# A change to a kernel

A Trainium2 kernel in Tile. Each change is traced through the code before it is run; then its result is given, and at the end why.

## The inputs

From the reference program:

~~~python
kernel_name = 'mk_rec_standalone_d1_rec_5a0562'
def setup_inputs(seed: int = 0):
    np.random.seed(seed)
    _w = jnp.asarray
    def _rec_inputs():
        import jax
        import jax.numpy as jnp
        _rk = jax.random.key(seed)
        r_x = -0.000520686 + 1.00062 * jax.random.normal(jax.random.fold_in(_rk, 1), (1024, 64, 16), jnp.float32)
        return r_x
    r_x = _rec_inputs()
    def _L0_rec_setup():
        import jax, jax.numpy as jnp
        import numpy as np
        B, F, E = (2048, 64, 16)
        CROSS = [128, 128, 128]
        def _cin_forward(x, Ws, bs, fc_w, fc_b, split_half=True):
            x0 = x
            h = x
            xs = []
            n = len(Ws)
            for i in range(n):
                z = jnp.einsum('bfe,bge->bfge', x0, h)
                Bn, f0, fh, e = z.shape
                z = z.reshape(Bn, f0 * fh, e)
                y = jnp.einsum('oc,bce->boe', Ws[i], z) + bs[i][None, :, None]
                if split_half and i != n - 1:
                    half = y.shape[1] // 2
                    x_i, h = (y[:, :half, :], y[:, half:, :])
                else:
                    x_i, h = (y, y)
                xs.append(x_i)
            pooled = jnp.sum(jnp.concatenate(xs, axis=1), axis=2)
            return pooled @ fc_w.T + fc_b
        key = jax.random.key(seed)
        ks = jax.random.split(key, 16)
        x = jax.random.normal(ks[0], (B, F, E), dtype=jnp.float32)
        prev = F
        ws, bs = ([], [])
        fc_in = 0
        for i, out_ch in enumerate(CROSS):
            in_ch = F * prev
            s = 1.0 / np.sqrt(in_ch)
            ws.append(jax.random.uniform(ks[1 + 2 * i], (out_ch, in_ch), jnp.float32, -s, s))
            bs.append(jax.random.uniform(ks[2 + 2 * i], (out_ch,), jnp.float32, -s, s))
            if i != len(CROSS) - 1:
                out_ch //= 2
            prev = out_ch
            fc_in += prev
        sfc = 1.0 / np.sqrt(fc_in)
        fc_w = jax.random.uniform(ks[10], (1, fc_in), jnp.float32, -sfc, sfc)
        fc_b = jax.random.uniform(ks[11], (1,), jnp.float32, -sfc, sfc)
        return {'x': x, 'W0': ws[0], 'b0': bs[0], 'W1': ws[1], 'b1': bs[1], 'W2': ws[2], 'b2': bs[2], 'fc_w': fc_w, 'fc_b': fc_b}
    _L0_rec_all = _L0_rec_setup()
    _L0_rec_in = {k: v for k, v in _L0_rec_all.items() if k in ('W0', 'b0', 'W1', 'b1', 'W2', 'b2', 'fc_w', 'fc_b', )}
    del _L0_rec_all
    return {
        "r_x": r_x,
        "L0_rec_W0": _L0_rec_in["W0"],
        "L0_rec_b0": _L0_rec_in["b0"],
        "L0_rec_W1": _L0_rec_in["W1"],
        "L0_rec_b1": _L0_rec_in["b1"],
        "L0_rec_W2": _L0_rec_in["W2"],
        "L0_rec_b2": _L0_rec_in["b2"],
        "L0_rec_fc_w": _L0_rec_in["fc_w"],
        "L0_rec_fc_b": _L0_rec_in["fc_b"],
    }
~~~

## The kernel

This version passes the check below.

~~~python
from contextlib import ExitStack
import concourse.bass as bass
import concourse.tile as tile
from concourse import mybir
from concourse._compat import with_exitstack
F32 = mybir.dt.float32
AF = mybir.ActivationFunctionType
ALU = mybir.AluOpType
AX = mybir.AxisListType
F = 64
E = 16
B = 1024
CB = 32
N = CB * E
H2 = N // 2
NCH = B // CB
NI = 4
NJ = 4
NT = NI * NJ
XR = 128 + NI
EXT = 96
HEAD = [2, 3, 0, 1]
NF = len(HEAD)
KEPT = HEAD[-2:]
NV = 200
FIRST = 4
SQ = slice(96, 128)
@with_exitstack
def cin_kernel(ctx, tc, xra, xrb, wh, w0r, w1h, w2t, wx1, wx0, vec, out):
    nc = tc.nc
    ctx.enter_context(tc.manual_schedule())
    const = ctx.enter_context(tc.tile_pool(name="const", bufs=1))
    setup = ctx.enter_context(tc.tile_pool(name="setup", bufs=1))
    xp = ctx.enter_context(tc.tile_pool(name="xp", bufs=3))
    zp = ctx.enter_context(tc.tile_pool(name="zp", bufs=12))
    sp = ctx.enter_context(tc.tile_pool(name="sp", bufs=2))
    ps = ctx.enter_context(tc.tile_pool(name="ps", bufs=2, space=bass.MemoryType.PSUM))
    dr = ctx.enter_context(tc.tile_pool(name="dr", bufs=1, space=bass.MemoryType.DRAM))
    halves = [slice(0, F), slice(F, 128)]
    def const_tile(name, shape):
        return const.tile(shape, F32, tag=name, name=name)
    def z_tile(name):
        return zp.tile([128, NI, N], F32, tag="z", name=name)
    def flat_tile(name):
        return z_tile(name).rearrange("p i n -> p (i n)")
    def set_tile(name):
        return setup.tile([128, NI * N], F32, tag="set", name=name)
    vs = const_tile("vs", [128, NV])
    nc.scalar.dma_start(out=vs, in_=vec)
    fc2, bh1, bh2 = vs[:, 0:1], vs[:, 1:2], vs[0:64, 2:3]
    bcol, fcol, fcb = vs[:, 3:5], vs[:, 5:7], vs[:, 7:8]
    w0ds, fcr = vs[:, 8:72], vs[:, 72:200]
    fv2 = const_tile("fv2", [128, 32])
    nc.scalar.copy(fv2, fc2.to_broadcast([128, 32]))
    v0w = const_tile("v0w", [128, 2, F])
    v1w = const_tile("v1w", [128, 2, F])
    misc = ps.tile([128, N], F32, tag="acc", name="misc", bufs=4)
    zeros = nc.const_aps.tensor(0.0, [128, 128])
    for n in (128,) * 6 + (64,):
        nc.tensor.matmul(misc[:, 0:n], zeros, zeros[:, 0:n], start=True, stop=True)
    shift = const_tile("shift", [128, 96])
    nc.gpsimd.memset(shift, 0.0)
    for base in (0, 64, -64):
        nc.gpsimd.affine_select(
            out=shift, in_=shift, compare_op=ALU.not_equal, fill=1.0, base=base,
            pattern=[[-1, 96]], channel_multiplier=1,
        )
    ones = const_tile("ones", [128, 2])
    nc.gpsimd.memset(ones, 0.0)
    nc.gpsimd.memset(ones[0:64, 0:1], 1.0)
    nc.gpsimd.memset(ones[64:128, 1:2], 1.0)
    w_all = const_tile("w_all", [128, NT, 192])
    w_sq = const_tile("w_sq", [128, 192])
    res = const_tile("res", [128, 128])
    xas, xbs, xxs, xrs, sqs = {}, {}, {}, {}, {}
    def load_xa(c, at=slice(0, NI)):
        if c not in xas or at.start == 0:
            xas[c] = xp.tile([128, NI, N], F32, tag="xa", name=f"xa_{c}")
        nc.sync.dma_start(
            out=xas[c][:, at, :],
            in_=bass.AP(
                tensor=xra.tensor, offset=c * XR * N + at.start * N,
                ap=[[N, 128], [1, (at.stop - at.start) * N]],
            ),
        )
    def load_xb(c, first=NJ):
        xb = xp.tile([128, NJ, N], F32, tag="xb", name=f"xb_{c}")
        for at in (slice(0, first), slice(first, NJ)):
            if at.start < NJ:
                nc.sync.dma_start(out=xb[:, at, :], in_=xrb[c, :, at, :])
        xbs[c] = [xb[:, j, :] for j in range(NJ)]
    def load_shared(first):
        xr = xrs[first] = sp.tile([128, 2, N], F32, tag="xr", name=f"xr_{first}")
        for k in (first // 2, first // 2 + 1):
            xxs[k] = sp.tile([128, N], F32, tag="xx", name=f"xx_{k}", bufs=4)
        for n in range(4):
            c = first + n
            nc.sync.dma_start(
                out=xr[32 * n : 32 * n + 32],
                in_=bass.AP(
                    tensor=xra.tensor, offset=c * XR * N, ap=[[N, 32], [32 * N, 2], [1, N]]
                ),
            )
            nc.sync.dma_start(out=xxs[c // 2][halves[c % 2]], in_=xra[c, 0:F])
        sqs[first] = sp.tile([128, N], F32, tag="sq", name=f"sq_{first}")
        nc.scalar.activation(sqs[first], xr[:, 0, :], AF.Square)
    def load_chunk(c):
        load_xa(c)
        load_xb(c)
    c0, c1, c2, c3 = HEAD
    w0t = z_tile("w0t")
    w2s = [flat_tile(f"w2_{k}") for k in range(2)]
    w1s = set_tile("w1s")
    load_xa(c0, slice(0, 1))
    load_xa(c0, slice(1, 4))
    nc.sync.dma_start(out=w0t[:, 0, :], in_=wh)
    load_xa(c1, slice(0, 1))
    nc.sync.dma_start(out=w0t[:, 1:NJ, :], in_=w0r)
    load_xa(c1, slice(1, 4))
    w0s = [w0t[:, j, :].rearrange("p (i v g) -> p i v g", v=2, g=F) for j in range(NJ)]
    xb_gps = xp.tile([128, NJ, N], F32, tag="xb", name="xb_gps")
    for k in range(2):
        nc.sync.dma_start(out=w2s[k], in_=w2t[k])
    nc.sync.dma_start(out=w1s, in_=w1h)
    load_xa(c2)
    load_xb(c2, 1)
    def shifted(c, j, tag):
        xbs.setdefault(c, {})[j] = ps.tile(
            [128, N], F32, tag=tag, name=f"xp_{c}_{j}", bufs=4 if tag == "acc" else 2
        )
    def shift_pair(c, js):
        for r, j in enumerate(js):
            for h in range(2):
                at = 4 * (j + 1) + 16 * h
                nc.tensor.matmul(
                    xbs[c][j][halves[h]], shift[halves[r], at : at + F],
                    xas[c][halves[r], 0, :], start=True, stop=True,
                )
    for j, tag in enumerate(("y", "y", "set", "acc")):
        shifted(c0, j, tag)
    shift_pair(c0, (0, 1))
    shift_pair(c0, (2, 3))
    acc = const_tile("acc", [128, 2, NCH // 2, CB])
    hb = const_tile("hb", [128, NF // 2, N])
    accs, uus, zs, ys, parts = {}, {}, {}, {}, {}
    def new_acc(c, n=N, tag="acc"):
        if c == NCH - 1:
            parts[c] = [
                (ps.tile([128, H2], F32, tag=tag, name=f"acc_{c}_{n}", bufs=bufs), cols)
                for n, (tag, bufs, cols) in enumerate(
                    (("acc", 4, slice(0, H2)), ("set", 2, slice(H2, N)))
                )
            ]
            return
        accs[c] = ps.tile([128, n], F32, tag=tag, name=f"acc_{c}", bufs=4 if tag == "acc" else 2)
    def product(c, j, first=0, last=NI, engine=nc.vector):
        if first == 0:
            zs[c, j] = z_tile(f"z_{c}_{j}")
        at = slice(first, last)
        engine.tensor_tensor(
            zs[c, j][:, at, :], xas[c][:, at, :],
            xbs[c][j].unsqueeze(1).to_broadcast([128, last - first, N]), ALU.mult,
        )
        if j == NJ - 1:
            nc.scalar.activation(zs[c, j][SQ, 0, :], xas[c][SQ, 0, :], AF.Square)
    def w_cols(c):
        return slice(64, 192) if c % 2 else slice(0, 128)
    def tiles(j):
        return (1, 2, 3, 0) if j == NJ - 1 else range(NI)
    def pieces(c):
        return parts[c] if c in parts else [(accs[c], slice(0, N))]
    def contract(c, j, piece=0):
        acc_c, cols = pieces(c)[piece]
        for i in tiles(j):
            t = j * NI + i
            nc.tensor.matmul(
                acc_c, w_all[:, t, w_cols(c)], zs[c, j][:, i, cols],
                start=(t == 0 and c % 4 < 2), stop=(t == NT - NI and c % 4 >= 2),
            )
    def contract_shared(first):
        chunks = range(first, first + 4)
        ends = chunks if first == 0 else chunks[:2]
        for k in (first // 2, first // 2 + 1):
            ys[k] = ps.tile([128, N], F32, tag="y", name=f"y_{k}")
        groups = {c: slice(32 * (c % 4), 32 * (c % 4) + 32) for c in chunks}
        for m in range(2):
            for c, at in groups.items():
                n, xr = c % 2, xrs[first][groups[c], m]
                for acc_c, cols in pieces(c):
                    nc.tensor.matmul(
                        acc_c[halves[1 - n]], v1w[at, m], xr[:, cols],
                        start=(m == 0 and c not in ends), stop=False,
                        tile_position=(at.start, 64 * (1 - n)),
                    )
                nc.tensor.matmul(
                    ys[c // 2][halves[n]], v0w[at, m], xr, start=(m == 0), stop=(m == 1),
                    tile_position=(at.start, 64 * n),
                )
        for c, at in groups.items():
            for acc_c, cols in pieces(c):
                for n in range(2):
                    h = n == c % 2
                    nc.tensor.matmul(
                        acc_c[halves[n]], w_sq[at, w_cols(c)][:, 64 * n : 64 * n + 64],
                        sqs[first][at, cols], start=h and (first == 0 or c not in ends),
                        stop=(c in ends), tile_position=(at.start, 64 * n),
                    )
    def half_contract(c, *js, last=None):
        for j in js:
            for i in tiles(j):
                t = j * NI + i
                for n in range(2):
                    nc.tensor.matmul(
                        accs[c][halves[n]], w_all[:, t, 0:64],
                        zs[c, j][:, i, n * H2 : (n + 1) * H2],
                        start=(t == 0), stop=(j == last and i == tiles(j)[-1]),
                    )
    def keep_h1(c):
        for n in range(2):
            nc.scalar.activation(
                hb[halves[c % 2], c // 2, n * H2 : (n + 1) * H2], accs[c][halves[n]],
                AF.Identity, bias=bh1[halves[n]],
            )
    def head_q(k, j):
        for i in tiles(j):
            t = j * NI + i
            for c in (2 * k, 2 * k + 1):
                nc.tensor.matmul(
                    accs[c][halves[1 - c % 2]], w_all[:, t, 64:128], zs[c, j][:, i, :],
                    start=(t == 0), stop=False,
                )
    def uu_tile(k):
        if k not in uus:
            uus[k] = sp.tile([128, 2, N], F32, tag="uu", name=f"uu_{k}")
        return uus[k]
    def factors(c, which=slice(0, 1)):
        uu = uu_tile(c // 2)[halves[c % 2], 0, :]
        h = halves[c % 2]
        for acc_c, cols in pieces(c)[which]:
            q = sp.tile([128, N], F32, tag="q", name=f"q_{c}_{cols.start}")
            nc.scalar.copy(q[h, cols], acc_c[64 - h.start : 128 - h.start])
            if c in HEAD:
                hc = hb[h, c // 2, :]
                nc.vector.tensor_tensor(hc, acc_c[h], hc, ALU.add)
                nc.vector.tensor_tensor(uu, hc, q[h], ALU.mult)
                continue
            nc.vector.scalar_tensor_tensor(
                uu[:, cols], acc_c[h], bh1[h], q[h, cols], ALU.add, ALU.mult
            )
    def x_v0x(k):
        nc.vector.scalar_tensor_tensor(uu_tile(k)[:, 1, :], ys[k], cx, xxs[k], ALU.add, ALU.mult)
    def sums(k, rows=slice(0, 128), of=slice(0, 2), half=slice(0, CB)):
        nc.vector.tensor_reduce(
            acc[rows, of, k, half],
            uus[k][rows, of, E * half.start : E * half.stop].rearrange("p k (b e) -> p k b e", e=E),
            AX.X,
            ALU.add,
        )
    def h1_weights(j, other=None):
        nc.vector.tensor_tensor(
            w_all[:, j * NI : (j + 1) * NI, 0:64], w0s[j][:, :, 0, :],
            w0s[j][:, :, 1, :] if other is None else other, ALU.add,
        )
    new_acc(c0, H2)
    nc.scalar.copy(xb_gps[:, 0, :], xbs[c0][1])
    xbs[c0][1] = xb_gps[:, 0, :]
    for i in (0, 2):
        product(c0, 1, i, i + 2, engine=nc.gpsimd)
    w0p = ps.tile([128, 2, NI, F], F32, tag="set", name="w0p")
    w0q = misc.rearrange("p (j i g) -> p j i g", i=NI, g=F)
    w0o = [w0p[:, 0], w0p[:, 1], w0q[:, 0], w0q[:, 1]]
    product(c0, 0, 0, 1)
    product(c0, 0, 1, 2)
    nc.scalar.copy(w0o[0], w0s[0][:, :, 1, :])
    h1_weights(0, w0o[0])
    product(c0, 0, 2, NI)
    nc.scalar.copy(w0o[1], w0s[1][:, :, 1, :])
    product(c0, 2, 0, 2)
    h1_weights(1, w0o[1])
    product(c0, 2, 2, NI)
    for j in (2, 3):
        nc.scalar.copy(w0o[j], w0s[j][:, :, 1, :])
    nc.vector.memset(w0o[3][SQ, 0, :], 0.0)
    for j in (2, 3):
        h1_weights(j, w0o[j])
    half_contract(c0, 0)
    for j, tag in ((0, "y"), (3, "acc"), (1, "y"), (2, "set")):
        shifted(c1, j, tag)
    shift_pair(c1, (0, 3))
    half_contract(c0, 1)
    shift_pair(c1, (1, 2))
    new_acc(c1, H2)
    nc.scalar.copy(xb_gps[:, 1, :], xbs[c1][3])
    xbs[c1][3] = xb_gps[:, 1, :]
    product(c0, 3)
    load_chunk(c3)
    half_contract(c0, 2, 3, last=3)
    keep_h1(c0)
    for j in range(NJ - 1):
        product(c1, j)
    product(c1, NJ - 1, engine=nc.gpsimd)
    v2r = flat_tile("v2r")[:, 0:1024].rearrange("p (n c) -> p n c", n=2)
    v2t = res[:, 0:F]
    for n in range(2):
        pv = ps.tile([128, 512], F32, tag=("set", "y")[n], name=f"pv2_{n}")
        for k in range(4):
            nc.tensor.matmul(
                pv[32 * k : 32 * k + 32], fv2, w2s[n][:, k * 512 : (k + 1) * 512],
                start=True, stop=True,
                tile_position=(0, 32 * k),
            )
        nc.vector.transpose(v2r[:, n, :], pv)
    v2q = v2r.rearrange("p n (s r) -> p (n s) r", r=32)[:, :, 0]
    for h in range(2):
        at = slice(32 * h, 32 * h + 32)
        nc.vector.tensor_copy(v2t[halves[h], at], v2q[halves[h]])
        nc.scalar.copy(v2t[halves[1 - h], at], v2q[halves[h]])
    half_contract(c1, 0, 3, 1)
    m_sb = z_tile("m_sb")
    pms = [
        ps.tile([128, N], F32, tag=tag, name=f"pm_{m}", bufs=4 if tag == "acc" else 2)
        for m, tag in enumerate(("acc", "set", "y", "y"))
    ]
    for m in (0, 1):
        for n in range(2):
            for h in range(2):
                nc.tensor.matmul(
                    pms[m + 2 * n][halves[h ^ n]], v2t[halves[h]],
                    w1s[halves[h], (m + 2 * n) * N : (m + 2 * n + 1) * N], start=True, stop=True,
                )
    cx = const_tile("cx", [128, 1])
    pcx = ps.tile([128, 1], F32, tag="acc", name="pcx", bufs=4)
    for to in halves:
        nc.tensor.matmul(pcx[to], v2t[0:64], bh2, start=True, stop=True)
    xb2 = ps.tile([128, N], F32, tag="set", name=f"xp_{c2}_{NJ - 1}")
    nc.scalar.copy(xb2, xbs[c2][NJ - 1])
    xbs[c2][NJ - 1] = xb2
    for m in (0, 2, 1, 3):
        nc.scalar.copy(m_sb[:, m, :], pms[m])
    half_contract(c1, 2, last=2)
    md = dr.tile([EXT, EXT, F], F32, tag="md", name="md")
    row = EXT * F
    def m_ap(f1, f2, dims):
        return bass.AP(tensor=md.tensor, offset=md.offset + f1 * row + f2 * F, ap=dims)
    m_rows = m_sb.rearrange("p m c -> p (m c)")
    for half, queue in enumerate((nc.sync, nc.scalar)):
        queue.dma_start(
            out=m_ap(0, 32 * half, [[row, F], [1, 32 * F]]), in_=m_rows[halves[half]]
        )
    nc.sync.dma_start(out=m_ap(64, 32, [[row, 32], [1, 32 * F]]), in_=m_rows[64:96])
    nc.sync.dma_start(out=m_ap(32, 64, [[row, 32], [1, 32 * F]]), in_=m_rows[32:64])
    nc.sync.dma_start(out=m_ap(64, 64, [[row, 32], [1, 4 * F]]), in_=m_rows[0:32, 0 : 4 * F])
    nc.sync.dma_start(
        out=m_ap(64, 68, [[row, 4], [4 * F, 7], [1, 4 * F]]),
        in_=m_rows[0:4, 4 * F :].rearrange("p (k c) -> p k c", c=4 * F),
    )
    for j in (0, 1):
        xb3 = ps.tile([128, N], F32, tag="y", name=f"xp_{c3}_{j}")
        nc.scalar.copy(xb3, xbs[c3][j])
        xbs[c3][j] = xb3
    nc.scalar.copy(cx, pcx)
    keep_h1(c1)
    new_acc(c2, H2)
    for j in range(NJ):
        product(c2, j)
    product(c3, NJ - 1, engine=nc.gpsimd)
    half_contract(c2, *range(NJ), last=3)
    ms = set_tile("ms").rearrange("p (v t g) -> p v t g", v=2, g=F)
    def skewed(f1, f2, dims):
        at = len(dims) - 2
        return m_ap(f1, f2, dims[:at] + [[row + F, F]] + dims[at:])
    queues = (nc.sync, nc.scalar)
    def read_columns(j, queue, half):
        queue.dma_start(
            out=ms[halves[half], 1, j * NI : (j + 1) * NI],
            in_=skewed(0, 16 * half + 4 * (j + 1), [[row, NI], [1, F]]),
        )
    def read_rows(js, queue, half):
        queue.dma_start(
            out=ms[halves[half], 0].rearrange("p (j i) g -> p j (i g)", i=NI)[:, js],
            in_=skewed(
                16 * half + 4 * (js.start + 1), 0, [[4 * row, js.stop - js.start], [1, NI * F]]
            ),
        )
    for half, queue in enumerate(queues):
        read_rows(slice(0, 1), queue, half)
        read_columns(0, queue, half)
        read_rows(slice(1, NJ), queue, half)
    new_acc(c3, H2)
    for j in range(NJ - 1):
        product(c3, j)
    keep_h1(c2)
    half_contract(c3, 0, 3, 1, 2, last=2)
    for j in range(1, NJ):
        for half in range(2):
            read_columns(j, nc.scalar if half and j == 2 else nc.sync, half)
    dg = res[:, F:128]
    nc.sync.dma_start(out=dg[SQ], in_=m_ap(32, 32, [[row + F, 32], [1, F]]))
    nc.sync.dma_start(out=w_sq[:, 64:128], in_=m_ap(0, 0, [[0, 4], [row + F, 32], [1, F]]))
    def q_weights(j):
        at = slice(j * NI, (j + 1) * NI)
        nc.vector.tensor_tensor(w_all[:, at, 64:128], ms[:, 0, at], ms[:, 1, at], ALU.add)
    keep_h1(c3)
    for j in range(NJ):
        q_weights(j)
    nc.vector.tensor_copy(w_all[SQ, (NJ - 1) * NI, 64:128], dg[SQ])
    nc.scalar.copy(w_all[:, :, 128:192], w_all[:, :, 0:64])
    for to in (slice(0, 64), slice(128, 192)):
        nc.scalar.copy(w_sq[:, to], w0ds)
    for c in KEPT:
        new_acc(c, tag="set")
    for j in range(NJ):
        head_q(0, j)
    cst = const_tile("cst", [128, 1])
    made = set()
    def load_products(c, other=None):
        for n in (c,) if other is None else (c, other):
            if n not in made:
                load_chunk(n)
                if n % 4 == 1:
                    load_shared(n - 1)
                made.add(n)
        for j in range(NJ):
            product(c, j)
    def weigh(w, fc, out):
        nk, n = out.shape[-1], fc.shape[-1]
        w = w.rearrange("p (k c) -> p k c", c=n)
        nc.vector.tensor_tensor(w, w, fc.unsqueeze(1).to_broadcast([128, nk, n]), ALU.mult)
        nc.vector.tensor_reduce(out, w, AX.X, ALU.add)
    def to_groups(w, part):
        for at in range(0, 128, 32):
            for n in range(2):
                for m in range(2):
                    q = 64 * n + 32 * m
                    nc.scalar.copy(
                        w[at : at + 32, m, 32 * n : 32 * n + 32], part[q : q + 32]
                    )
    load_products(FIRST)
    w1x = set_tile("w1x")
    nc.sync.dma_start(out=w1x, in_=wx1)
    v1h = shift[:, 0:32]
    weigh(w1x, fcr[:, 64:128], v1h)
    to_groups(v1w, v1h)
    load_products(FIRST + 1)
    def v0_weights():
        w0x = flat_tile("w0x")
        nc.sync.dma_start(out=w0x, in_=wx0)
        v0h = shift[:, 32:64]
        weigh(w0x, fcr[:, 0:64], v0h)
        to_groups(v0w, v0h)
    NP = NCH // 2
    QP = NP // 4
    res = res.rearrange("p (k b) -> p k b", b=CB)
    outs = out.rearrange("(k h b) o -> h k (b o)", h=2, b=CB)
    def pool(k0, k1, part=0, **flags):
        g, at = k0 // QP, slice(k0 % QP, (k1 - 1) % QP + 1)
        nc.tensor.matmul(
            po[32 * g : 32 * g + 2, at, :], ones, acc[:, part, k0:k1, :],
            tile_position=(0, 32 * g), skip_group_check=True, **flags,
        )
    def finish(k0, k1, queue):
        g, at = k0 // QP, slice(k0 % QP, (k1 - 1) % QP + 1)
        rows = slice(32 * g, 32 * g + 2)
        nc.scalar.activation(
            res[rows, at, :], po[rows, at, :], AF.Identity, bias=cst[rows]
        )
        queue.dma_start(out=outs[:, k0:k1, :], in_=res[rows, at, :])
    order = [4, 5, 6, 7, 2, 3] + list(range(8, NCH))
    for s, c in enumerate(order):
        k, head = c // 2, c in HEAD
        if order[s - 1] in HEAD and not head:
            for n in range(NF // 2):
                x_v0x(n)
            for n in HEAD:
                factors(n)
                if n % 2:
                    sums(n // 2)
        if 0 < s < len(order) - 2 and s not in (2, 3):
            load_products(*order[s + 2 : s + (4 if s == 6 else 3)])
        if s in (2, 3):
            if s == 2:
                for n in order[4:6]:
                    load_chunk(n)
                load_shared(0)
            for j in (0, 1) if s == 2 else (2, 3):
                for n in order[4:6]:
                    product(n, j)
        if s == len(HEAD) + 5:
            pc = ps.tile([128, 1], F32, tag="set", name="pc")
            for j in range(2):
                nc.tensor.matmul(
                    pc, fcol[:, j : j + 1].to_broadcast([128, 128]), bcol[:, j : j + 1],
                    start=(j == 0), stop=(j == 1),
                )
            nc.scalar.activation(cst, pc, AF.Identity, bias=fcb, scale=float(E))
        if not head:
            if c % 4 < 2:
                new_acc(c)
            for j in range(NJ):
                contract(c, j)
        elif c % 2:
            for n in (c - 1, c):
                new_acc(n)
            for j in range(NJ):
                head_q(k, j)
            contract_shared(0)
        if c % 4 == 1 and not head:
            for n in (1, 2):
                new_acc(c + n)
            contract_shared(c - 1)
        if s == 0:
            v0_weights()
            load_products(order[2], order[3])
        if c == HEAD[0] or c % 4 in (0, 3) and s and order[s - 1] not in HEAD:
            factors(order[s - 1])
            if order[s - 1] % 2:
                sums(order[s - 1] // 2)
        elif c % 4 == 2 and not head:
            factors(c - 2)
            factors(c - 1)
            x_v0x(k - 1)
            x_v0x(k)
            sums(k - 1)
    po = ps.tile([128, QP, CB], F32, tag="set", name="po")
    quarters = [(k, min(k + QP, NP - 1)) for k in range(0, NP, QP)]
    sums(NP - 1, of=slice(1, 2))
    sums(NP - 1, slice(0, 64), slice(0, 1))
    factors(NCH - 1)
    sums(NP - 1, slice(64, 128), slice(0, 1), slice(0, CB // 2))
    done = acc[:, :, 0 : NP - 1, :]
    nc.vector.tensor_tensor(done[:, 0], done[:, 0], done[:, 1], ALU.add)
    for j in range(NJ):
        if j == 2:
            for at in quarters:
                pool(*at, start=True, stop=True)
            pool(NP - 1, NP, 1, start=True, stop=False)
        contract(NCH - 1, j, 1)
    for at in quarters:
        finish(*at, nc.sync)
    factors(NCH - 1, slice(1, 2))
    sums(NP - 1, slice(64, 128), slice(0, 1), slice(CB // 2, CB))
    pool(NP - 1, NP, start=False, stop=True)
    finish(NP - 1, NP, nc.scalar)
def kernel(r_x, L0_rec_W0, L0_rec_b0, L0_rec_W1, L0_rec_b1, L0_rec_W2, L0_rec_b2, L0_rec_fc_w, L0_rec_fc_b):
    import numpy as np
    import concourse.bacc as bacc
    from concourse.bass_utils import run_bass_kernel_spmd as run
    p = np.arange(128)[:, None]
    t = np.arange(NT)[None, :]
    f = (p % F + t % NI) % F
    g = (p % F + 16 * (p // F) + 4 * (t // NI + 1)) % F
    x = np.asarray(r_x).reshape(NCH, CB, F, E).transpose(0, 2, 1, 3).reshape(NCH, F, N)
    xra = x[:, np.arange(XR) % F]
    xrb = x[:, g[:, ::NI]]
    w0 = np.asarray(L0_rec_W0).reshape(128, F, F)
    w1 = np.asarray(L0_rec_W1).reshape(128, F, F)
    w2 = np.asarray(L0_rec_W2).reshape(128, F, F)
    w0p = np.stack([w0[64:, f, g], w0[64:, g, f]]).transpose(2, 3, 0, 1)
    d = np.arange(32)
    w0p[SQ, NT - NI, 0] = w0[64:, 32 + d, 32 + d].T
    w0p = w0p.reshape(128, NJ, N)
    w1q = w1[64:].reshape(64, 2, 2, 16 * F)
    w1q = np.stack([w1q[:, :, 0], w1q[:, ::-1, 1]], axis=2).transpose(1, 0, 2, 3).reshape(128, 32 * F)
    b0, b1, b2 = (np.asarray(b) for b in (L0_rec_b0, L0_rec_b1, L0_rec_b2))
    fc = np.asarray(L0_rec_fc_w)[0]
    vec = np.concatenate([
        np.stack([
            fc[128:], np.tile(b0[64:], 2), np.tile(b1[64:], 2), np.concatenate([b0[:64], b1[:64]]),
            b2, fc[:128], fc[128:], np.full(128, np.asarray(L0_rec_fc_b)[0]),
        ], axis=1),
        np.tile(w0[64:, d, d].T, (4, 1)),
        np.tile(fc[:128], (128, 1)),
    ], axis=1)
    def summed(w):
        return w.reshape(w.shape[0], F, 2, 32).transpose(2, 1, 3, 0).reshape(128, -1)
    ins = {
        "xra": xra,
        "xrb": xrb,
        "wh": w0p[:, 0],
        "w0r": w0p[:, 1:],
        "w1h": w1q,
        "w2t": w2.reshape(128, 2, 2, 16, 2, 32).transpose(2, 0, 1, 4, 3, 5).reshape(2, 128, 32 * F),
        "wx1": summed(w1[:64]),
        "wx0": summed(w0[:64]),
        "vec": vec,
    }
    nc = bacc.Bacc("TRN2", target_bir_lowering=False, num_devices=1)
    arrays, args = {}, []
    for name, a in ins.items():
        a = np.ascontiguousarray(a)
        arrays[f"in_{name}"] = a
        args.append(nc.dram_tensor(f"in_{name}", a.shape, mybir.dt.from_np(a.dtype), kind="ExternalInput").ap())
    o = nc.dram_tensor("out_0", (B, 1), F32, kind="ExternalOutput").ap()
    with tile.TileContext(nc) as tc:
        cin_kernel(tc, *args, o)
    r = run(nc, [arrays], core_ids=[0])
    return r.results[0]["out_0"]
~~~

## The check

Each version is built for the chip and then run in the instruction-level simulator with its race detector on. The run must end, and the outputs must be finite and agree with the reference within bounds. A version can fail by a data race, a semaphore race, a deadlock, NaN or inf, wrong values, a read of memory that it has not written, or a refusal by the build. The simulator fills memory that was never written with NaN and refuses most reads of bytes that still belong to an earlier tile. Tile gives a tile its slot at its first write; tiles of one tag take their slots in the order in which the code first writes them, while other ready work may be reordered; a deadlock over slots is found when the kernel is built.

## Change 1, to the kernel above

~~~diff
--- before.py
+++ after.py
@@ -73,14 +73,14 @@
     w_sq = const_tile("w_sq", [128, 192])
     res = const_tile("res", [128, 128])
     xas, xbs, xxs, xrs, sqs = {}, {}, {}, {}, {}
-    def load_xa(c, at=slice(0, NI)):
-        if c not in xas or at.start == 0:
+    def load_xa(c, at=slice(0, NI), rows=slice(0, 128)):
+        if at.start == rows.start == 0:
             xas[c] = xp.tile([128, NI, N], F32, tag="xa", name=f"xa_{c}")
         nc.sync.dma_start(
-            out=xas[c][:, at, :],
+            out=xas[c][rows, at, :],
             in_=bass.AP(
-                tensor=xra.tensor, offset=c * XR * N + at.start * N,
-                ap=[[N, 128], [1, (at.stop - at.start) * N]],
+                tensor=xra.tensor, offset=(c * XR + rows.start + at.start) * N,
+                ap=[[N, rows.stop - rows.start], [1, (at.stop - at.start) * N]],
             ),
         )
     def load_xb(c, first=NJ):
@@ -111,9 +111,11 @@
     w0t = z_tile("w0t")
     w2s = [flat_tile(f"w2_{k}") for k in range(2)]
     w1s = set_tile("w1s")
-    load_xa(c0, slice(0, 1))
-    load_xa(c0, slice(1, 4))
+    for rows in halves:
+        load_xa(c0, slice(0, 1), rows)
     nc.sync.dma_start(out=w0t[:, 0, :], in_=wh)
+    load_xa(c0, slice(1, 2))
+    load_xa(c0, slice(2, 4))
     load_xa(c1, slice(0, 1))
     nc.sync.dma_start(out=w0t[:, 1:NJ, :], in_=w0r)
     load_xa(c1, slice(1, 4))
@@ -262,17 +264,17 @@
             w0s[j][:, :, 1, :] if other is None else other, ALU.add,
         )
     new_acc(c0, H2)
+    w0p = ps.tile([128, 2, NI, F], F32, tag="set", name="w0p")
+    w0q = misc.rearrange("p (j i g) -> p j i g", i=NI, g=F)
+    w0o = [w0p[:, 0], w0p[:, 1], w0q[:, 0], w0q[:, 1]]
+    nc.scalar.copy(w0o[0], w0s[0][:, :, 1, :])
+    h1_weights(0, w0o[0])
     nc.scalar.copy(xb_gps[:, 0, :], xbs[c0][1])
     xbs[c0][1] = xb_gps[:, 0, :]
     for i in (0, 2):
         product(c0, 1, i, i + 2, engine=nc.gpsimd)
-    w0p = ps.tile([128, 2, NI, F], F32, tag="set", name="w0p")
-    w0q = misc.rearrange("p (j i g) -> p j i g", i=NI, g=F)
-    w0o = [w0p[:, 0], w0p[:, 1], w0q[:, 0], w0q[:, 1]]
     product(c0, 0, 0, 1)
     product(c0, 0, 1, 2)
-    nc.scalar.copy(w0o[0], w0s[0][:, :, 1, :])
-    h1_weights(0, w0o[0])
     product(c0, 0, 2, NI)
     nc.scalar.copy(w0o[1], w0s[1][:, :, 1, :])
     product(c0, 2, 0, 2)
~~~

### Trace

1. Hunks in order.
 - Hunk 1: `load_xa` gains `rows`. The allocation test becomes `at.start == rows.start == 0`, and both the SBUF destination and the DRAM offset now use `rows`. It touches pool `xp`, tag "xa" (3 buffers).
 - Hunk 2: the first load of chunk `c0` (2) is split into two partition halves. The load of blocks 1 to 3 moves behind the `wh` load and is split into blocks 1 and 2..3. All are on the sync queue.
 - Hunk 3: `w0p` (PSUM tag "set", 2 buffers), `w0q`, `w0o`, the scalar copy into `w0o[0]` and `h1_weights(0, ...)` move ahead of the `xb_gps` copy and the first products.

2. Does the new test allocate exactly one tile per chunk?
 - Call 1, `at`=0:1 and `rows`=0:64: the chain is 0 == 0 == 0, so `xa_2` is created.
 - Call 2, `rows`=64:128: 0 == 64 is false, so the tile in `xas[2]` is kept.
 - Calls 1:2 and 2:4 have starts 1 and 2, so they keep it too.
 - Chunk 3: 0:1 with default rows creates `xa_3`, and 1:4 keeps it.
 - Later `load_chunk` calls pass the defaults and create one tile each, as under the old `or at.start == 0`.
 No call with a nonzero start comes before the creating call for its chunk, so the dropped `c not in xas` is never missed.

3. Are the source addresses right? The layout wanted is `xas[c][p, i] = xra[c, p + i]`.
 - Offset `(c * XR + rows.start + at.start) * N` for the second half: (2*132 + 64 + 0)*512 with `[[512, 64], [1, 512]]` gives rows 64..127, placed in partitions 64..127, block 0.
 - For 1:2: offset row 1, 128 partitions, 512 elements, so partition p gets row p+1.
 - For 2:4: offset row 2, 1024 elements, so partition p gets rows p+2 and p+3. The highest row is 127+3 = 130, under XR = 132.
 - The default full load gives `[[512, 128], [1, 2048]]` at row 0, identical to the old form.
 Blocks 0, 1, 2 and 3 are all covered, in all 128 partitions, with no element of a destination named twice. The overlapping source rows are only read, and the Trainium skill allows a source to repeat.

4. Shapes and legality of the split loads. The destination `xas[2][0:64, 0:1, :]` has 64 partitions from dim 0 and a contiguous run of 512 floats. The source is 64 by 512, so element counts agree. The `[.., 1, 512]` against `[.., 512]` form differs from the old 0:1 load only in its partition count. These are plain fp32 copies issued from sync, with no cast or transpose. Descriptors are a few per partition, far below the limit of 65,535.

5. Could a reader see block 0 before the second half has landed? `shift_pair(c0, (0, 1))` reads `xas[c][halves[r], 0, :]` for r = 0 and 1. The dependency tracking records each write to the tile, so r = 0 needs the first half's DMA and r = 1 the second's. `product(c0, 0, 0, 1)` reads all 128 partitions of block 0 and depends on both. The gpsimd product over blocks 0..1 depends on three DMAs, and over 2..3 on one. Completion is not FIFO on a queue, but each wait is derived from the particular writer. No hand-made semaphore appears anywhere. The extra DMAs therefore lengthen wait lists and open no gap.

6. Does the name `rows` at function level disturb a closure? `sums` takes `rows` as a parameter, `finish` assigns a local `rows`, and `load_xa` takes its own. `m_rows` and `row` are other names. Nothing reads the outer `rows` after the loop. `halves` is defined well before the loop.

7. PSUM tag "set": is the first-write order altered? The first tile is `xp_2_2`, written by `shift_pair(c0, (2, 3))`, which stays ahead in the code. The second is `w0p`, now first written by the moved scalar copy. The third is `xp_3_2`, from `shift_pair(c1, (1, 2))`, still later. `w0p` takes the second free slot and waits for nobody.
 `xp_3_2` needs `xp_2_2` released, and its last reader is `product(c0, 2, 2, NI)` on vector. That needs `xa_2` and the PE shift, both ahead of the waiting matmul.

8. Queue order on scalar and vector: could the move form a cycle?
 - Scalar: the `w0o[0]` copy waits for the `wh` DMA only. Then `xb_gps[:, 0]` waits for the PE shift of j=1.
 - Vector: `h1_weights(0)` waits for the scalar copy and `wh`, then `product(c0, 0, 0, 1)` follows.
 - Sync: the `wh` load stands third, behind two loads into a fresh tile; `w0t` is a first z slot. None of them waits on compute.
 Every wait points to something earlier or to an input DMA, so the chain is acyclic.
 The remaining blocks 1..3 arrive after `wh`, but nothing before `wh` needs them.

9. Names and values in the moved block. `misc` is allocated and written by the zero matmuls earlier, and `w0s` is set in the load section, so `w0q` and `w0o` resolve. `h1_weights(0)` writes `w_all[:, 0:4, 0:64]`, whose first reader is `half_contract(c0, 0)`, still later. `w0o[1]` is written into the same bank by scalar after `h1_weights(0)` has read `w0o[0]`. Same-bank accesses by two engines inside one tile are serialized by the bank tracking. The vector add takes one PSUM input and one SBUF input, which is legal.

10. The "acc" and "z" tags. The acc sequence is `misc`, `xp_2_3`, `acc_2`, `xp_3_3`, then `acc_3`, unchanged. `misc` is still last read by `h1_weights` for j = 2 and 3, ahead of `acc_3`'s first matmul in `half_contract(c1, ...)`. The z sequence is `w0t`, `w2_0`, `w2_1`, `z_2_1`, `z_2_0`, `z_2_2`: the moved lines allocate no z tile. No space grows.

11. Weighing. The arithmetic is the same operations on the same values, and only issue order and load granularity differ. The riskiest new access is the full-partition read of block 0 after the split load. It closes on `out=xas[c][rows, at, :]` called for both entries of `halves` into the single tile kept by the new test. The forecast is a pass, with slight doubt left for how the builder handles one more wait per instruction.

Verdict before the run: it passes the check (chance of passing: 95 in 100).

### Result

The version passed the check.

## Why change 1 passed

A near version deadlocked:

~~~text
DeadlockException: Deadlock detected!
Tile xa_1_201 (needed by I-202, InstDMACopy from kernel.py::79) is waiting for a slot of tag 'xa' of pool 'xp' (bufs=3); all of that tag's slots are held by xa_0_127, xa_2_113, xa_3_119.
If the tiles on a line above must be live at the same time, raise bufs= for their tag or give some of them another tag.
  line 596, in kernel: with tile.TileContext(nc) as tc:
~~~

From that version to this one:

~~~diff
--- before.py
+++ after.py
@@ -75,5 +75,5 @@
     xas, xbs, xxs, xrs, sqs = {}, {}, {}, {}, {}
     def load_xa(c, at=slice(0, NI), rows=slice(0, 128)):
-        if c not in xas:
+        if at.start == rows.start == 0:
             xas[c] = xp.tile([128, NI, N], F32, tag="xa", name=f"xa_{c}")
         nc.sync.dma_start(
~~~

The fragile place is the tile choice in `load_xa`, because chunks 2 and 3 are loaded twice. The head loads both. Later, at `s == 2`, `for n in order[4:6]: load_chunk(n)` loads them again, since `order[4:6]` is 2 and 3. Pool `xp` has three slots for tag "xa", and the first fills are `xa_2`, `xa_3`, `xa_0`. `load_chunk(c3)` then writes `xa_1`, the fourth tile.

The line `if at.start == rows.start == 0:` creates a new tile at that full reload, so the first `xa_2` and `xa_3` end at their last head readers and free their slots, one of which `xa_1` takes. The row-split second half (`rows.start` 64) and the block loads (`at.start` 1 and 2) still fall into the tile that exists.

The near version tested `if c not in xas:`. The reload then found both chunks in the dictionary and wrote the old tiles, so their releases moved behind work that comes after `xa_1`. The message shows this: `xa_1_201` waits, and the slots are held by `xa_0_127`, `xa_2_113`, `xa_3_119`. That `xa_0` stays held because its product readers are coded after `xa_1`'s load is likely; the message names only the holders. The rule comes from the code and the message: a tile keeps its slot until its last access.

The trace in hindsight. The forecast was right. Step 2 decided it: it evaluated the new test on every kind of call and found that `load_chunk` calls with defaults "create one tile each". No step that carries the verdict is false. Step 7 is wrong that `xp_3_2` needs `xp_2_2` released: `w0p` holds the other "set" slot, and its last reader `h1_weights(1, w0o[1])` is coded before `product(c0, 2, 2, NI)`, so the release of either tile would do. Step 2 left a gap: it never noticed that chunks 2 and 3 are loaded a second time at `s == 2`, so it did not say why a fresh tile on reload matters, and step 11 named the split read of block 0 as the riskiest access instead. Step 10 counted "acc" and "z" but not "xa", the tag where the near version deadlocked. The pass settles the doubt about extra waits in step 11, for the build and the simulator. A run on a chip: not run.

To carry over. When a change rewrites the condition under which a load helper makes a new tile, list every call per key, including reloads much later, and check that a reload gets a fresh tile rather than extending an old one past the tag's slot count.
